# A change to a kernel

A Trainium2 kernel in raw Bass. Each change is traced through the code before it is run; then its result is given, and at the end why.

## The inputs

From the reference program:

~~~python
kernel_name = 'mk_conv_attn_hybrid_d2_conv_nhwc384_r4_77bb5d'
~~~

The reference program's inputs, by name, type and shape:

~~~text
x: float32 [8, 32, 32, 96]
L0_conv_Wg: float32 [96, 8]
L0_conv_bg: float32 [8]
L0_conv_W1: float32 [8, 96, 384]
L0_conv_b1: float32 [8, 384]
L0_conv_W2: float32 [8, 384, 96]
L0_conv_b2: float32 [8, 96]
L1_attn_w_attn: float32 [288, 96]
L1_attn_b_attn: float32 [288]
L1_attn_w_proj: float32 [96, 96]
L1_attn_b_proj: float32 [96]
L1_ffn_gate_w: float32 [96, 4]
L1_ffn_gate_b: float32 [4]
L1_ffn_w1: float32 [4, 96, 384]
L1_ffn_b1: float32 [4, 384]
L1_ffn_w2: float32 [4, 384, 96]
L1_ffn_b2: float32 [4, 96]
~~~

## The kernel

This version passes the check below. Parts that the changes do not touch are left out, as marked.

~~~python
from collections import namedtuple
from contextlib import ExitStack
import concourse.bass as bass
from concourse import mybir
F32 = mybir.dt.float32
F16 = mybir.dt.float16
BF16 = mybir.dt.bfloat16
I32 = mybir.dt.int32
U32 = mybir.dt.uint32
ALU = mybir.AluOpType
ACT = mybir.ActivationFunctionType
AX = mybir.AxisListType.X
P = 128
NIMG, T, D = 8, 1024, 96
TT = T // P
CH = 512
NC = T // CH
TC = CH // P
HID = 384
HT = HID // P
EA, EC = 8, 4
NE = EA + EC
H, HD = 6, 16
TR = 3
ONE = D
WS = 64.0
MS = 256.0
MROW = 96
NEG = -1.0e30
GA, GC = NC * EA, NC * EC
MAXU = H * (TC + 2 * TC)
W1_PARTS = NE // 2
STEPS = 2 * (TC + 2 * TC)
SU = STEPS * TR
FIRST_LOOP = 3
HB = 3
ZEROS = 8
SLOTS_A, SLOTS_C = TC * GA, TC * (GC + 1)
class Count:
    def __init__(self):
        self.k = 0
    def value(self, times=1, plus=0):
        return self.k * times + plus
class Image:
    def __init__(self, it, off):
        self.it, self.off = it, off
    def value(self, per, k):
        return self.it * per + (self.off * per + k)
def wait(eng, sem, value):
# ... lines 50 to 64 stand in the diff
CHORES = {
    "x_load":       (1, 0),
    "x_turn":       (1, 1),
    "gn_stats":     (1, 0),
    "gn_mean":      (1, 1),
    "gn_spread":    (1, 1),
    "gn_apply":     (1, 0),
    "logits_a":     (1, 1),
    "exp_a":        (1, 0),
# ... lines 74 to 76 left out
    "ln1":          (0, 0),
    "ln1_apply":    (0, 0),
    "x1_turn":      (0, 1),
    "qk":           (0, 1),
    "val":          (-1, 1),
    "keep_x1":      (-1, 0),
    "max":          (-1, 0),
    "maxima":       (-1, 1),
    "sum_inverse":  (-2, 0),
    "normalise_y":  (-2, 0),
    "project":      (-2, 1),
    "ln2":          (-2, 0),
    "ln2_apply":    (-2, 0),
    "x2_turn":      (-2, 1),
    "logits_c":     (-2, 1),
    "exp_c":        (-2, 0),
    "route_c":      (-2, 0),
    "gates_c":      (-2, 1),
    "bias_c":       (-2, 1),
    "store":        (-2, 0),
# ... lines 97 to 103 left out
def placed(*items):
    at = {}
    for slot, chore, unit, *off in items:
        at.setdefault(slot, []).append((chore, unit, off[0] if off else CHORES[chore][0]))
    return at
def maxima_at(first, last, n0, n1):
    return [(slot, "max", n0 + k) for slot, ks in spread(n1 - n0, range(first, last + 1)).items() for k in ks]
VALUES = [(0, "val", 0), (2, "val", 1)]
TO_X2 = [(4, "sum_inverse", 0), (16, "normalise_y", 0), (17, "normalise_y", 1), (19, "project", 0),
         (21, "project", 1), (22, "ln2", 0), (23, "ln2", 1)]
KEEP = [(22, "keep_x1", 0)]
# ... lines 115 to 122 stand in the diff
FRONT = [(1, "x1_turn", 0), (3, "x1_turn", 1), (5, "qk", 0), (7, "qk", 1), (12, "qk", 2), (14, "qk", 3)]
SOFT = placed((0, "exp_a", 0), (0, "route_a", 0), (1, "route_a", 1), (2, "route_a", 2), (4, "store", 0),
              (10, "gates_a", 0), (20, "bias_a", 0), (22, "bias_a", 1), *FRONT)
MAX_A = 56
def schedule(it):
    if isinstance(it, int) and it == 0:
        first = [(0, "split_w2", 0), (1, "route_a", 0, 0), (1, "route_a", 1, 0), (1, "route_a", 2, 0),
                 (2, "split_w1", 1), (3, "gates_a", 0, 0), (4, "bias_a", 0, 0), (5, "bias_a", 1, 0),
                 (6, "split_w2", 1), (7, "x_load", 0)]
        first += [(8 + 2 * n, ("split_w1", "split_w2")[n % 2], 2 + n // 2) for n in range(2 * W1_PARTS - 4)]
        first += [(25 + n, "turn_watt", n) for n in range(3)] + [(29 + n, "turn_wp", n) for n in range(2)]
        first += [(32 + 2 * n, "zero", n) for n in range(ZEROS)]
        return placed(*first, *GN), placed((0, "gn_apply", 0)), placed()
    if isinstance(it, int) and it == 1:
        first = [(0, "logits_a", 0, 0), (0, "exp_a", 0, 0), (1, "route_a", 0, 0), (1, "route_a", 1, 0),
                 (2, "route_a", 2, 0), (4, "gates_a", 0, 0), (5, "bias_a", 0, 0), (6, "bias_a", 1, 0),
                 (7, "ln1", 0, -1), (8, "ln1", 1, -1), (8, "x_load", 0), (11, "ln1_apply", 0, -1),
                 (12, "ln1_apply", 1, -1)]
        first += [(14 + 2 * n, "x1_turn", n, -1) for n in range(NC)] + [(18 + 2 * n, "qk", n, -1) for n in range(2 * NC)]
# ... lines 142 to 167 stand in the diff
                   *maxima_at(3, SLOTS_A - 1, 0, MAX_A)),
            placed(*beside_c, *maxima_at(7, 24, MAX_A, MAXU), (26, "maxima", 0)), SOFT)
PROLOGUE = ["split_gate", "x_turn", "x_turn", "gn_stats", "gn_mean", "gn_spread", "split_w1", "gn_apply", "logits_a",
            "exp_a"]
def chores(it, phase, slot):
# ... lines 173 to 188 stand in the diff
        before = m.k
        chore(name, unit, b)
        m.k = before + CHORES[name][1]
def prologue(m, chore):
    for n, name in enumerate(PROLOGUE):
        run_chores(m, chore, [(name, n - 1 if name == "x_turn" else 0, Image(0, 0))])
MAX_UNITS = [(h, i, part) for h in range(H) for i in range(TT) for part in range(1 if i < TC else 2)]
SOFT_STEPS = [(t, c, j) for t in range(2) for c in range(NC) for j in range(TC * (c + 1))]
DIAGONAL = [n for n, (t, c, j) in enumerate(SOFT_STEPS) if j >= TC * c]
def build(nc, x, cWg, cbg, cW1, cb1, cW2, cb2, w_attn, b_attn, w_proj, b_proj,
          fWg, fbg, fW1, fb1, fW2, fb2, out):
    nc.disable_value_cache = True
    with ExitStack() as ctx:
# ... lines 202 to 222 left out
        group = sb("group", [D, D])
# ... lines 224 to 228 left out
        gst = sb("gst", [D, NC, 6])
# ... lines 230 to 235 left out
        xah = sb("xah", [ONE + 1, T], F16)
        xal = sb("xal", [ONE + 1, T], F16)
        acc = sb("acc", [P, TT, D])
# ... lines 239 to 242 left out
        class Routing:
            def __init__(self, n):
# ... lines 245 to 250 left out
                self.first = sb(f"first{n}", [P, TT, 8])
                self.second = sb(f"second{n}", [P, TT, 8])
# ... lines 253 to 281 left out
        xch = sb("xch", [ONE + 1, T], F16)
        xcl = sb("xcl", [ONE + 1, T], F16)
# ... lines 284 to 287 left out
        qs = sb("qs", [MROW + 2, H, T], F16)
        ks = sb("ks", [MROW + 2, H, T], F16)
        vaug = sb("vaug", [P, TT, H, 32])
        probs = sb("probs", [P, 3, TR, CH])
        qk_dram = nc.dram_tensor("qk_dram", (2, 2, D, T), F16, kind="Internal").ap()
        rsum_dram = nc.dram_tensor("rsum_dram", (H, T), F32, kind="Internal").ap()
        ps_u = [ctx.enter_context(nc.psum_tensor(f"ps_u{i}", [P, CH], F32)) for i in range(2)]
        ps_y = [ctx.enter_context(nc.psum_tensor(f"ps_y{i}", [P, CH], F32)) for i in range(2)]
# ... lines 296 to 303 stand in the diff
        wg_loaded, b2a_loaded, b2c_loaded = sem("wg_loaded"), sem("b2a_loaded"), sem("b2c_loaded")
        watt_loaded, wproj_loaded = sem("watt_loaded"), sem("wproj_loaded")
        w1_loaded = [sem(f"w1_loaded{i}") for i in range(W1_PARTS)]
        w2_loaded = [sem(f"w2_loaded{i}") for i in range(W1_PARTS)]
        zeroed = sem("zeroed")
        zeroed_late = sem("zeroed_late")
        consts = sem("consts")
        ident_ready = sem("ident_ready")
# ... lines 312 to 315 left out
        m_full, m_free = sem("m_full"), sem("m_free")
        up_full, h_ready = sem("up_full"), sem("h_ready")
        hl_ready = sem("hl_ready")
        y_full, y_free = sem("y_full"), sem("y_free")
        mx_full, mx_free = sem("mx_full"), sem("mx_free")
        s_full, p_ready = sem("s_full"), sem("p_ready")
        causal = sem("causal")
        pv_step = sem("pv_step")
        pv_free = sem("pv_free")
# ... lines 325 to 333 left out
        sub_c, exp_c, gates_c, gt_c = sem("sub_c"), sem("exp_c"), sem("gates_c"), sem("gt_c")
# ... lines 335 to 342 left out
        x2_ready, x1r_ready = sem("x2_ready"), sem("x1r_ready")
        xo_ready, out_done = sem("xo_ready"), sem("out_done")
        QK_DMAS = 2 * 3
        half = SU // 2
# ... lines 347 to 350 left out
        def _(sp):
            sp.dma_start(wg_raw[0:D, 0:EA], cWg).then_inc(wg_loaded, 16)
            sp.dma_start(wg_raw[D:D + 1, 0:EA], cbg.rearrange("(a e) -> a e", a=1)).then_inc(wg_loaded, 16)
            sp.dma_start(wg_raw[0:D, EA:NE], fWg).then_inc(wg_loaded, 16)
            sp.dma_start(wg_raw[D:D + 1, EA:NE], fbg.rearrange("(a e) -> a e", a=1)).then_inc(wg_loaded, 16)
            raw = w1_raw[:].rearrange("d (e f) -> d e f", e=NE)
            def load_w1(part):
                e = 2 * part
                w, b, e0 = (cW1, cb1, e) if e < EA else (fW1, fb1, e - EA)
# ... lines 360 to 363 left out
            def load_w2(part):
                e = 2 * part
                w, e0 = (cW2, e) if e < EA else (fW2, e - EA)
# ... lines 367 to 372 left out
            for t in range(TT):
                sp.dma_start(b2a[8 * t:8 * t + EA, t, :], cb2).then_inc(b2a_loaded, 16)
# ... lines 375 to 384 left out
            for t in range(TT):
                sp.dma_start(b2c[8 * t:8 * t + EC, t, :], fb2).then_inc(b2c_loaded, 16)
            sp.wait_ge(zeroed_late, 1)
            def keep_qk(s, b):
                wait(sp, qk_split, b.value(2, s + 1))
                for n, part in enumerate((qk_h, qk_l)):
                    sp.dma_start(qk_dram[n, s], part[:, s, :]).then_inc(qk_out, 16)
            def stack_qk(t, b):
                wait(sp, s_full, b.value(SU, (t - 1) * half))
                wait(sp, qk_out, b.value(64, 64))
                heads = slice(TR * t, TR * (t + 1))
                for s, (dst, parts) in enumerate(((qs, (0, 1, 0)), (ks, (0, 0, 1)))):
                    for n, part in enumerate(parts):
# ... lines 398 to 400 left out
            def stack_maxima(b):
                wait(sp, m_split, b.value(1, 1))
                for n, part in enumerate((mth, mtl)):
                    sp.dma_start(qs[MROW + n:MROW + n + 1, :, :].rearrange("a h (i q) -> a (h i) q", q=P),
                                 part[:]).then_inc(m_stacked, 16)
            def spread_sums(b):
                wait(sp, yt_ready, b.value(1, 1))
# ... lines 408 to 412 left out
                wait(sp, rsum_ready, b.value(1, 1))
                sp.dma_start(rsum_dram.rearrange("h (i q) -> (h i) q", q=P), rsum[:]).then_inc(rsum_out, 16)
                wait(sp, rsum_out, b.value(16, 16))
                for g in range(TR):
                    sp.dma_start(rb[32 * g:32 * g + 32, :, :], rsum_dram.rearrange("(t g) q -> g t q", g=TR)[g:g + 1]
                                 .partition_broadcast(32)).then_inc(rb_in, 16)
            def chore(name, k, b):
                if name == "qk" and k % NC == NC - 1:
                    keep_qk(k // NC, b)
                    if k // NC == 1:
                        for t in range(2):
# ... lines 424 to 431 stand in the diff
                for n in range(STEPS + 1):
                    for name, k, b in chores(it, 2, n):
                        chore(name, k, b)
                if attend:
                    spread_sums(Image(it, -1))
            walk(iteration)
        @block.gpsimd
        def _(pool):
# ... lines 440 to 445 left out
            g.memset(group[:], 1.0 / 3.0)
# ... lines 447 to 454 left out
            for tile, value in ((xah, 1.0), (xal, 0.0), (xbh, 1.0), (xbl, 0.0), (xch, 1.0), (xcl, 0.0)):
                g.memset(tile[ONE:ONE + 1, :], value)
            pool.drain()
            grouped = group[:].rearrange("p (a r) -> p a r", r=3)
# ... lines 459 to 469 left out
            def clear_future(n, b):
                pool.wait_ge(p_ready, b.value(SU, (n + 1) * TR))
# ... lines 472 to 485 left out
                g.tensor_tensor(dst, dst, power[:], ALU.pow)
                pool.drain()
                g.tensor_tensor(shift, shift, dst, ALU.mult).then_inc(done, 1)
            def chore(name, k, b):
                if name == "gn_spread":
                    rstd(grstd[:], gvar[:], gn_var, gn_rstd, b)
                if name == "ln1" and k == 1:
                    rstd_shift(rstd1[:], shift1[:], mv1, ln1_var, ln1_rstd, b)
# ... lines 494 to 501 stand in the diff
                            pool.wait_ge(h_ready, grp.value(HT, j + 1))
                            g.tensor_tensor(hidl[:, grp.k % HB, j, :], hid[:, j, :], hidh[:, grp.k % HB, j, :],
                                            ALU.subtract).then_inc(hl_ready, 1)
                        for name, k, b in chores(it, phase, slot):
                            chore(name, k, b)
                    if up:
                        grp.k += 1
                for n in range(STEPS + 1):
                    if attend and n in DIAGONAL:
                        clear_future(n, Image(it, -1))
                    for name, k, b in chores(it, 2, n):
                        chore(name, k, b)
            for name in PROLOGUE:
                chore(name, 0, Image(0, 0))
            walk(iteration)
        @block.tensor
        def _(pe):
# ... lines 519 to 521 left out
            def split(dst, wh, wl, xh, xl, moving_x):
                pairs = ((wh, xh), (wl, xh), (wh, xl))
                for n, (w, v) in enumerate(pairs):
                    a, b = (w, v) if moving_x else (v, w)
                    last = mm(dst, a, b, n == 0, n == 2)
                return last
            def shared():
                wait(pe, m_free, m.value())
                m.k += 1
            def turn(src, c):
                shared()
                for i in range(TC):
                    last = nc.tensor.transpose(ps_m[0:D, P * i:P * (i + 1)], src[:, TC * c + i, :], ident[:])
                last.then_inc(m_full, 1)
            def logits(xh, xl, e0, n):
                shared()
                for t in range(TT):
                    tok = slice(P * t, P * (t + 1))
                    last = split(ps_m[:, 8 * t:8 * t + n], wgh[:, e0:e0 + n], wgl[:, e0:e0 + n],
                                 xh[:, tok], xl[:, tok], False)
                last.then_inc(m_full, 1)
# ... lines 543 to 545 left out
                nc.tensor.transpose(ps_m[:, 0:P], r.gates[:].rearrange("p t e -> p (t e)"), ident[:]
                                    ).then_inc(m_full, 1)
            def bias2(r, b2, ready, b, c):
                pe.wait_ge(ready, b.value(1, 1))
                shared()
                mm(ps_m[:, 0:TC * D], r.gt[:],
                   b2[:, TC * c:TC * (c + 1), :].rearrange("p t d -> p (t d)")).then_inc(m_full, 1)
            def group_mean(part, b):
                pe.wait_ge(gn_in, b.value(2, part))
# ... lines 555 to 561 stand in the diff
                tok = slice(CH * c, CH * (c + 1))
                bank = ps_u[(HT * grp.k + j) % 2]
                split(bank[:], w1h[:, w], w1l[:, w], xh[:, tok], xl[:, tok], True).then_inc(up_full, 1)
            def second_layer(group, n, i):
                e = EA * group.moe + group.e
                out = ps_y[n % 2][:, D * i:D * (i + 1)]
                tok = slice(P * i, P * (i + 1))
                if i == 0:
                    pe.wait_ge(h_ready, HT * (n + 1))
                    wait(pe, y_free, n - 1)
                for j in range(HT):
                    for part in range(2):
                        mm(out, hidh[:, n % HB, j, tok], w2s[:, e * HT + j, part, :], j == 0 and part == 0, False)
                if i == 0:
                    pe.wait_ge(hl_ready, HT * (n + 1))
                for j in range(HT):
# ... lines 578 to 590 stand in the diff
                        pe.wait_ge(w1_ready, W1_PARTS)
                        pe.wait_ge(w2_ready, W1_PARTS)
                        pe.wait_ge(b2c_loaded, 16 * TT)
                        pe.wait_ge(consts, 1)
                        pe.wait_ge(watt_ready, 1)
                        pe.wait_ge(zeroed_late, 1)
                    for slot in slots:
                        j = slot % TC
                        if up and j < HT:
                            first_layer(it, up, j)
                        if older and j < 2:
                            second_layer(older, grp.k - 2, 2 + j)
                        if down and j >= 2:
# ... lines 604 to 611 stand in the diff
                            for i in (j - 2,) if up or j == 2 else (1, 2, 3):
                                second_layer(down, grp.k - 1, i)
                        run_chores(m, chore, chores(it, phase, slot))
                    older = down if up else None
                    if up:
                        grp.k += 1
            def qk(s, c, b):
                pe.wait_ge(xb_ready, b.value(NC, NC))
                w = slice(D * s, D * (s + 1))
# ... lines 621 to 623 left out
            def values(c):
                w = slice(2 * D, 3 * D)
                shared()
                for i in range(TC):
                    tok = slice(P * (TC * c + i), P * (TC * c + i + 1))
                    last = split(ps_m[:, D * i:D * (i + 1)], wqh[:, w], wql[:, w], xbh[:, tok], xbl[:, tok], False)
                last.then_inc(m_full, 1)
            def maximum(b, k):
                h, i, part = MAX_UNITS[k]
                if k == 0:
                    pe.wait_ge(qk_stacked[0], b.value(16 * QK_DMAS, 16 * QK_DMAS))
                    wait(pe, p_ready, b.value(SU, 0))
                if k == MAXU // 2:
                    pe.wait_ge(qk_stacked[1], b.value(16 * QK_DMAS, 16 * QK_DMAS))
                wait(pe, mx_free, b.value(MAXU, k - 2))
# ... lines 639 to 642 left out
                last = mm(bank[:, 0:w], qs[0:MROW, h, P * i:P * (i + 1)], ks[0:MROW, h, k0:k0 + w],
                          True, not diagonal)
                if diagonal:
                    last = mm(bank[:, w - P:w], identb[:], mask_q[:], False, True)
                last.then_inc(mx_full, 1)
# ... lines 648 to 651 left out
            def soft_scores(b, n):
# ... lines 653 to 655 left out
                for g in range(TR):
                    k = n * TR + g
                    if n == 0 and g == 0:
                        pe.wait_ge(m_stacked, b.value(32, 32))
                        pe.wait_ge(mx_free, b.value(MAXU, MAXU))
                    if k == len(ps_r):
                        pe.wait_ge(h_ready, grp.value(HT, 0))
                    if k >= len(soft_banks):
                        pe.wait_ge(p_ready, b.value(SU, k - len(soft_banks) + 1))
# ... lines 665 to 667 left out
            def soft_values(b, n):
# ... lines 669 to 674 left out
                else:
                    pe.wait_ge(p_ready, b.value(SU, (n + 1) * TR))
                if n == 0:
                    pe.wait_ge(v_ready, b.value(NC, NC))
                if j == 0:
                    wait(pe, pv_free, b.value(4, 2 * t + c - 1))
                for g in range(TR):
                    last = mm(ps_y[(2 * t + c) % 2][32 * g:32 * g + 32, off:off + w],
                              vaug[:, j, t * TR + g, :], probs[:, n % 3, g, 0:w],
                              j == 0, j == TC * (c + 1) - 1)
                last.then_inc(pv_step, 1)
            def softmax(it, b, attend, early):
                for n in range(STEPS + 2):
                    if n < STEPS and attend and not (early and n == 0):
                        soft_scores(b, n)
                    if n == 2 and attend:
                        wait(pe, y_free, grp.value())
                    if n > 1 and attend:
                        soft_values(b, n - 2)
                    run_chores(m, chore, chores(it, 2, n))
            def project(c):
                shared()
                for i in range(TC):
                    q = P * (TC * c + i)
                    for t in range(2):
                        last = mm(ps_m[:, D * i:D * (i + 1)], yt[:, t, q:q + P], wp[:, t, :], t == 0, t == 1)
                last.then_inc(m_full, 1)
            def chore(name, k, b):
# ... lines 703 to 706 left out
                if name in ("gn_mean", "gn_spread"):
                    if name == "gn_mean" and isinstance(b.value(1, 0), int) and b.value(1, 0) == 0:
                        pe.wait_ge(zeroed, 1)
                    group_mean(1 if name == "gn_mean" else 2, b)
                if name == "logits_a":
                    if isinstance(b.value(1, 0), int) and b.value(1, 0) == 0:
                        pe.wait_ge(wg_ready, 1)
                    pe.wait_ge(xt_free, b.value(1, 1))
                    logits(xah, xal, 0, EA)
# ... lines 716 to 719 left out
                if name == "x1_turn":
                    pe.wait_ge(xn1_ready, b.value(NC, k + 1))
                    turn(xn1, k)
                if name == "qk":
                    qk(k // NC, k % NC, b)
                if name == "val":
# ... lines 726 to 728 left out
                if name == "maxima":
                    maxima_turn(b)
                if name == "project":
                    pe.wait_ge(yn_ready, b.value(2, 2))
                    project(k)
                if name == "x2_turn":
                    pe.wait_ge(xn2_ready, b.value(NC, k + 1))
                    turn(xn2, k)
                if name == "logits_c":
                    pe.wait_ge(xc_ready, b.value(NC, NC))
                    logits(*operand_c(b), EA, EC)
                if name == "gates_c":
                    gates_turn(rc_, gates_c, b)
                if name == "bias_c":
                    bias2(rc_, b2c, gt_c, b, k)
                if name == "turn_watt":
                    if k == 0:
                        pe.wait_ge(watt_loaded, 32)
                    shared()
                    nc.tensor.transpose(ps_m[0:D, 0:D], watt[:, k, :], ident[0:D, 0:D]).then_inc(m_full, 1)
                if name == "turn_wp":
                    if k == 0:
                        pe.wait_ge(wproj_loaded, 48)
# ... lines 752 to 762 stand in the diff
            pe.wait_ge(b2a_loaded, 16 * TT)
            walk(iteration)
        @block.scalar
# ... lines 766 to 773 stand in the diff
                            act.wait_ge(up_full, grp.value(HT, j + 1))
                            if j == 0:
                                wait(act, y_full, grp.value(1, 1 - HB))
                            wait(act, hl_ready, grp.value(HT, j + 1 - HT))
                            bank = ps_u[(HT * grp.k + j) % 2]
                            a.activation(hid[:, j, :], bank[:], ACT.Gelu, scale=1.0 / WS)
                            a.activation(hidh[:, grp.k % HB, j, :], bank[:], ACT.Gelu, scale=1.0 / WS
                                         ).then_inc(h_ready, 1)
                        run_chores(m, chore, chores(it, phase, slot))
                    if up:
                        grp.k += 1
# ... lines 785 to 787 left out
            def ln_apply(dst, src, rstd, shift, got, ready, b, half):
                if half == 0:
                    act.wait_ge(got, b.value(1, 1))
                for t in range(TC * half, TC * (half + 1)):
                    last = a.activation(dst[:, t, :], src[:, t, :], ACT.Identity, bias=shift[:, t:t + 1],
                                        scale=rstd[:, t:t + 1])
                last.then_inc(ready, 1)
            def x_load(b):
                wait(act, acc_ready, b.value(1, 0))
                act.dma_start(xin[:], x_d[b.value(1, 0)]).then_inc(x_loaded, 16)
            def store(b):
                act.wait_ge(xo_ready, b.value(1, 1))
                act.dma_start(out_d[b.value(1, 0)], xo[:]).then_inc(out_done, 16)
            def softmax(it, b, attend):
                for n in range(STEPS + 1):
                    if attend and n < STEPS:
                        t, c, j = SOFT_STEPS[n]
                        w = CH * (c + 1) - max(CH * c, P * j)
                        if n < 3:
                            wait(act, pv_step, b.value(STEPS, 0))
                        else:
                            act.wait_ge(pv_step, b.value(STEPS, n - 2))
                        for g in range(TR):
                            k = n * TR + g
                            act.wait_ge(s_full, b.value(SU, k + 1))
                            a.activation(probs[:, n % 3, g, 0:w], soft_bank(k)[:, 0:w], ACT.Exp,
                                         scale=float(HD) ** -0.5).then_inc(p_ready, 1)
                    run_chores(m, chore, chores(it, 2, n))
            def chore(name, k, b):
                if name == "x_load":
                    x_load(b)
                if name == "x_turn":
                    if k == 0:
                        wait(act, xt_free, b.value(1, 0))
# ... lines 822 to 824 left out
                if name in ("x1_turn", "x2_turn", "qk"):
                    c = k % NC
                    high, unscale = {"x1_turn": (xbh[0:D, :], 1.0), "x2_turn": (operand_c(b)[0][0:D, :], 1.0),
                                     "qk": (qk_h[:, k // NC, :], 1.0 / WS)}[name]
                    if name == "x1_turn" and k == 0:
                        wait(act, v_ready, b.value(NC, 0))
                    if name == "qk" and k == 0:
                        wait(act, qk_out, b.value(64, 0))
# ... lines 833 to 836 left out
                if name == "ln1_apply":
                    ln_apply(xn1, x1, rstd1, shift1, ln1_rstd, xn1_ready, b, k)
                if name == "ln2_apply":
                    ln_apply(xn2, x2, rstd2, shift2, ln2_rstd, xn2_ready, b, k)
                if name == "exp_a":
                    exponentials(ra, sub_a, exp_a, EA, b)
                if name == "exp_c":
                    exponentials(rc_, sub_c, exp_c, EC, b)
                if name == "val":
                    if k == 0:
                        wait(act, pv_step, b.value(STEPS, 0))
                        if isinstance(b.value(1, 0), int) and b.value(1, 0) == 0:
# ... lines 849 to 851 left out
                    a.activation(vaug[:, TC * k:TC * (k + 1), :, 0:HD],
                                 ps_m[:, 0:TC * D].rearrange("p (t h d) -> p t h d", t=TC, h=H),
                                 ACT.Copy, scale=1.0 / WS)
                    act.drain().then_inc(m_free, 1)
                    act.nop().then_inc(v_ready, 1)
                if name == "keep_x1":
                    wait(act, x2_ready, b.value(1, 0))
                    act.wait_ge(ln1_var, b.value(1, 1))
# ... lines 860 to 867 stand in the diff
            walk(iteration)
            act.wait_ge(out_done, 16 * NIMG)
        @block.vector
        def _(dve):
            m, grp = Count(), Count()
            his = Count()
            v = nc.vector
            def split(hi, lo, src, scale):
# ... lines 876 to 888 left out
            def split_turned(xh, xl, c, ready):
                tok = slice(CH * c, CH * (c + 1))
                low_part(xl[0:D, tok], xh[0:D, tok], 1.0)
# ... lines 892 to 900 left out
            def top_two(r):
                for dst, n in ((r.first, 0), (r.second, 1)):
                    v.tensor_tensor(dst[:], expert[:], r.idx[:, :, n:n + 1].to_broadcast([P, TT, 8]), ALU.is_equal)
                dve.drain()
                v.tensor_tensor(r.first[:], r.first[:], r.second[:], ALU.add)
# ... lines 906 to 926 left out
            def combine(group, out):
                r, c, e = (ra, rc_)[group.moe], group.c, group.e
                dve.wait_ge(y_full, grp.value(1, 1))
                wait(dve, y_free, grp.value())
                for i in range(TC):
                    t = TC * c + i
                    last = v.scalar_tensor_tensor(out=out[:, t, :], in0=ps_y[grp.k % 2][:, D * i:D * (i + 1)],
                                                  scalar=r.gates[:, t, e:e + 1], in1=acc[:, t, :],
# ... lines 935 to 959 stand in the diff
                    v.bn_stats(st[:, t, :], src[:, t, :])
                dve.drain()
                for t in tiles:
                    v.bn_aggr(mv[:, t, :], st[:, t, :])
                if half == 1:
                    dve.drain().then_inc(ready, 1)
            def split_qk(s, c, b):
                if s == 0 and c == 0:
                    wait(dve, qk_out, b.value(64, 0))
                tok = slice(CH * c, CH * (c + 1))
                low_part(qk_l[:, s, tok], qk_h[:, s, tok], 1.0 / WS)
                if c == NC - 1:
                    dve.drain().then_inc(qk_split, 1)
            def maximum(b, k):
                h, i, part = MAX_UNITS[k]
                w = min(CH, P * (i + 1) - CH * part)
                if k == 0 and isinstance(b.value(1, 0), int) and b.value(1, 0) == 0:
                    dve.wait_ge(zeroed_late, 1)
                dve.wait_ge(mx_full, b.value(MAXU, k + 1))
                v.tensor_reduce(mpart[:, h, i, part:part + 1], ps_r[k % 3][:, 0:w], AX, ALU.max
                                ).then_inc(mx_free, 1)
            def maxima(b):
# ... lines 982 to 984 left out
                wait(dve, m_stacked, b.value(32, 0))
# ... lines 986 to 988 left out
            def softmax(it, b, attend):
                ends = {TC: 0, TC + 2 * TC: 1, TC + 3 * TC: 2, 2 * (TC + 2 * TC): 3}
                for n in range(STEPS + 2):
                    run_chores(m, chore, chores(it, 2, n))
                    if attend and n - 1 in ends:
                        t, c = ends[n - 1] // NC, ends[n - 1] % NC
                        dve.wait_ge(pv_step, b.value(STEPS, n - 1))
                        v.tensor_copy(yt[:, t, CH * c:CH * (c + 1)], ps_y[ends[n - 1] % 2][0:D, :]).then_inc(pv_free, 1)
                if attend:
                    dve.drain().then_inc(yt_ready, 1)
            def chore(name, k, b):
                tiles = slice(TC * k, TC * (k + 1))
# ... lines 1001 to 1036 left out
                if name == "gn_stats":
                    dve.wait_ge(m_free, m.value())
                    for c in range(NC):
# ... lines 1040 to 1054 left out
                if name == "gn_apply":
# ... lines 1056 to 1058 left out
                    v.tensor_copy(xah[0:D, :], xt[:])
                    dve.drain()
                    v.tensor_tensor(xal[0:D, :], xt[:], xah[0:D, :], ALU.subtract).then_inc(xt_free, 1)
                if name == "logits_a":
                    scores(ra, EA, sub_a)
# ... lines 1064 to 1067 left out
                if name == "route_a" and k == 2:
# ... lines 1069 to 1071 left out
                    v.tensor_tensor(ra.prob[:], ra.ex[:], ra.first[:], ALU.mult)
                    dve.drain()
                    normalise(ra, ra.gates[:, 0:TT, :], ra.prob[:], EA, 0.0, WS).then_inc(gates_a, 1)
                if name == "gates_a":
                    gates_out(ra, gt_a, b)
                if name == "bias_a":
                    shared()
                    v.tensor_tensor(acc[:, tiles, :], ps_m[:, 0:TC * D].rearrange("p (t d) -> p t d", t=TC),
                                    xin[:, tiles, :], ALU.add).then_inc(m_free, 1)
                    if k == NC - 1:
                        dve.drain().then_inc(acc_ready, 1)
                if name == "ln1":
                    dve.drain()
                    ln_stats(x1, mv1, ln1_var, k)
                if name == "x1_turn":
                    if k == 0:
                        wait(dve, v_ready, b.value(NC, 0))
                    split_turned(xbh, xbl, k, xb_ready)
                if name == "qk":
                    split_qk(k // NC, k % NC, b)
                if name == "max":
                    maximum(b, k)
                if name == "maxima":
                    maxima(b)
                if name == "sum_inverse":
                    wait(dve, rsum_out, b.value(16, 0))
                    dve.wait_ge(sums_in, b.value(16 * H, 16 * H))
                    v.reciprocal(rsum[:], sums[:]).then_inc(rsum_ready, 1)
                if name == "normalise_y":
                    dve.wait_ge(rb_in, b.value(16 * TR, 16 * TR))
                    v.tensor_tensor(yt[:, k, :], yt[:, k, :], rb[:, k, :], ALU.mult).then_inc(yn_ready, 1)
                if name == "project":
                    if k == 0:
                        dve.wait_ge(x1r_ready, b.value(1, 1))
                    shared()
                    v.tensor_tensor(x2[:, tiles, :], ps_m[:, 0:TC * D].rearrange("p (t d) -> p t d", t=TC),
                                    x1r[:, tiles, :], ALU.add).then_inc(m_free, 1)
                    if k == NC - 1:
                        dve.drain().then_inc(x2_ready, 1)
                if name == "ln2":
                    ln_stats(x2, mv2, ln2_var, k)
                if name == "x2_turn":
                    split_turned(*operand_c(b), k, xc_ready)
                if name == "logits_c":
                    scores(rc_, EC, sub_c)
                if name == "route_c" and k == 0:
                    dve.wait_ge(exp_c, b.value(1, 1))
                    normalise(rc_, rc_.prob[:, :, 0:EC], rc_.ex[:, :, 0:EC], EC, 0.0, 1.0)
                    dve.drain()
                if name == "route_c" and k == 1:
                    largest(rc_, rc_.prob)
                if name == "route_c" and k == 2:
                    largest_at(rc_, rc_.prob)
                if name == "route_c" and k == 3:
                    top_two(rc_)
                    dve.drain()
                    v.tensor_tensor(rc_.ex[:, :, 0:EC], rc_.prob[:, :, 0:EC], rc_.first[:, :, 0:EC], ALU.mult)
                    dve.drain()
                    normalise(rc_, rc_.gates[:, 0:TT, 0:EC], rc_.ex[:, :, 0:EC], EC, 1e-9, WS).then_inc(gates_c, 1)
                if name == "gates_c":
                    gates_out(rc_, gt_c, b)
                if name == "bias_c":
                    dve.drain()
                    shared()
                    v.tensor_tensor(acc[:, tiles, :], ps_m[:, 0:TC * D].rearrange("p (t d) -> p t d", t=TC),
# ... lines 1137 to 1144 stand in the diff
_INS = ['x', 'L0_conv_Wg', 'L0_conv_bg', 'L0_conv_W1', 'L0_conv_b1', 'L0_conv_W2', 'L0_conv_b2',
        'L1_attn_w_attn', 'L1_attn_b_attn', 'L1_attn_w_proj', 'L1_attn_b_proj',
        'L1_ffn_gate_w', 'L1_ffn_gate_b', 'L1_ffn_w1', 'L1_ffn_b1', 'L1_ffn_w2', 'L1_ffn_b2']
def kernel(**inputs):
    import numpy as _np
    import concourse.bacc as _bacc
    from concourse import mybir as _mybir
    from concourse.bass_utils import run_bass_kernel_spmd as _run
# ... lines 1153 to 1158 left out
    args.append(nc.dram_tensor("out_dram", (NIMG, 32, 32, D), _mybir.dt.float32, kind="ExternalOutput").ap())
# ... lines 1160 to 1162 left out
~~~

## The check

Each version is built for the chip and then run in the instruction-level simulator with its race detector on. The run must end, and the outputs must be finite and agree with the reference within bounds. A version can fail by a data race, a semaphore race, a deadlock, NaN or inf, wrong values, a read of memory that it has not written, or a refusal by the build. The simulator fills memory that was never written with NaN and refuses most reads of bytes that still belong to an earlier tile.

## Change 1, to the kernel above

~~~diff
--- before.py
+++ after.py
@@ -50,15 +50,8 @@
     if not isinstance(value, int) or value > 0:
         eng.wait_ge(sem, value)
 def walk(iteration):
-    for it in range(FIRST_LOOP):
-        iteration(it, True, it >= 1, it >= 2)
-    for it in range(FIRST_LOOP, NIMG):
-        iteration(it, True, True, True)
-    iteration(NIMG, False, True, False)
-    iteration(NIMG + 1, False, False, True)
-    iteration(NIMG + 2, False, False, True)
-def image_c(it):
-    return Image(it, -3 if isinstance(it, int) and it > NIMG else -2)
+    for it in range(NIMG + 2):
+        iteration(it, 1 <= it <= NIMG)
 def spread(n, slots):
     slots = list(slots)
     return {s: range(n * i // len(slots), n * (i + 1) // len(slots)) for i, s in enumerate(slots)}
@@ -115,8 +108,6 @@
 TO_C = [(27, "ln2_apply", 0), (28, "ln2_apply", 1), (31, "x2_turn", 0), (33, "x2_turn", 1), (35, "logits_c", 0),
         (37, "exp_c", 0)]
 ROUTE_C = [(38, "route_c", 0), (40, "route_c", 1), (42, "route_c", 2), (45, "route_c", 3), (48, "gates_c", 0)]
-ROUTE_C_LATE = [(0, "route_c", 0), (0, "route_c", 1), (1, "route_c", 2), (1, "route_c", 3), (4, "gates_c", 0),
-                (5, "bias_c", 0), (6, "bias_c", 1)]
 GN = [(39, "x_turn", 0), (42, "x_turn", 1), (54, "gn_stats", 0), (56, "gn_mean", 0), (61, "gn_spread", 0)]
 GN_LATE = [(0, "gn_apply", 0), (1, "ln1", 0), (1, "ln1", 1), (2, "logits_a", 0), (4, "ln1_apply", 0),
            (4, "ln1_apply", 1)]
@@ -142,26 +133,28 @@
         return (placed(*first, (26, "val", 0), (28, "val", 1), (29, "keep_x1", 0),
                        *maxima_at(32, SLOTS_A - 1, 0, MAXU), *GN),
                 placed(*GN_LATE, (3, "maxima", 0)), SOFT)
-    if isinstance(it, int) and it == NIMG:
-        return (placed(*VALUES, (16, "sum_inverse", 0), (34, "normalise_y", 0), (35, "normalise_y", 1),
-                       (37, "project", 0), (40, "project", 1), (41, "keep_x1", 0),
-                       *maxima_at(3, SLOTS_A - 1, 0, MAXU)),
-                placed((0, "maxima", 0)),
-                placed((0, "ln2", 0), (1, "ln2", 1), (4, "ln2_apply", 0), (5, "ln2_apply", 1), (6, "x2_turn", 0),
-                       (8, "x2_turn", 1), (11, "logits_c", 0), (12, "exp_c", 0), (13, "route_c", 0),
-                       (14, "route_c", 1), (15, "route_c", 2), (16, "route_c", 3), (21, "gates_c", 0)))
-    if isinstance(it, int) and it == NIMG + 1:
+    if it == NIMG - 1:
+        return (placed(*VALUES, *TO_X2, *KEEP, *TO_C, *ROUTE_C, *maxima_at(3, SLOTS_A - 1, 0, MAXU)),
+                placed((0, "maxima", 0), (0, "ln1", 0), (0, "ln1", 1), (1, "ln1_apply", 0), (1, "ln1_apply", 1)),
+                placed(*FRONT))
+    if it == NIMG:
         return (placed(),
-                placed((1, "bias_c", 0, -3), (4, "bias_c", 1, -3), (5, "sum_inverse", 0), (14, "normalise_y", 0),
-                       (15, "normalise_y", 1), (16, "project", 0), (18, "project", 1), (19, "ln2", 0),
-                       (20, "ln2", 1), (25, "ln2_apply", 0), (26, "ln2_apply", 1), (28, "x2_turn", 0),
-                       (30, "x2_turn", 1)),
-                placed((0, "store", 0, -3)))
-    if isinstance(it, int) and it == NIMG + 2:
+                placed((0, "val", 0), (1, "bias_c", 0, -3), (3, "val", 1), (4, "sum_inverse", 0), (6, "bias_c", 1, -3),
+                       (12, "normalise_y", 0), (13, "normalise_y", 1), (14, "project", 0), (16, "project", 1),
+                       (17, "ln2", 0), (18, "ln2", 1), (19, "keep_x1", 0), (22, "ln2_apply", 0), (23, "ln2_apply", 1),
+                       (25, "x2_turn", 0), (27, "x2_turn", 1), (29, "logits_c", 0), (31, "exp_c", 0),
+                       (33, "route_c", 0), (34, "route_c", 1), (35, "route_c", 2), (38, "route_c", 3),
+                       (39, "store", 0, -3), (39, "gates_c", 0), (40, "bias_c", 0), (44, "bias_c", 1),
+                       *maxima_at(2, 43, 0, MAXU), (45, "maxima", 0)),
+                placed())
+    if it == NIMG + 1:
         return (placed(),
-                placed((0, "logits_c", 0, -3), (0, "exp_c", 0, -3),
-                       *((slot, name, unit, -3) for slot, name, unit in ROUTE_C_LATE)),
-                placed((0, "store", 0, -3)))
+                placed((3, "sum_inverse", 0), (7, "normalise_y", 0), (8, "normalise_y", 1), (9, "project", 0),
+                       (10, "project", 1), (10, "ln2", 0), (11, "ln2", 1), (12, "ln2_apply", 0), (13, "ln2_apply", 1),
+                       (14, "x2_turn", 0), (15, "x2_turn", 1), (17, "logits_c", 0), (18, "exp_c", 0),
+                       (19, "route_c", 0), (20, "route_c", 1), (21, "route_c", 2), (22, "route_c", 3),
+                       (23, "store", 0, -3), (23, "gates_c", 0), (24, "bias_c", 0), (26, "bias_c", 1)),
+                placed((0, "store", 0)))
     beside_c = [(1, "bias_c", 0), (5, "ln1", 0), (6, "bias_c", 1), (6, "ln1", 1), (10, "ln1_apply", 0),
                 (11, "ln1_apply", 1), (13, "gn_apply", 0), (18, "logits_a", 0)]
     return (placed((1, "x_load", 0), *VALUES, *TO_X2, *KEEP, *TO_C, *ROUTE_C, *GN,
@@ -173,16 +166,26 @@
     for name, unit, off in schedule(it)[phase].get(slot, ()):
         if off is None or not isinstance(it, int) or 0 <= it + off < NIMG:
             yield name, unit, Image(it, off or 0)
-Group = namedtuple("Group", "moe c e")
-def rounds(moe_a, moe_c):
-    groups = [Group(0, c, e) for c in range(NC) for e in range(EA)] * moe_a
-    groups += [Group(1, c, e) for c in range(NC) for e in range(EC)] * moe_c
-    if not moe_a:
+Group = namedtuple("Group", "moe c e b")
+def groups_of(it):
+    def dense(b, cs):
+        return [Group(1, c, e, b) for c in cs for e in range(EC)]
+    first = [Group(0, c, e, it) for c in range(NC) for e in range(EA)] if it < NIMG else []
+    if it == NIMG:
+        return first, dense(NIMG - 3, range(NC)) + dense(NIMG - 2, (0,))
+    if it == NIMG + 1:
+        return first, dense(NIMG - 2, (1,)) + dense(NIMG - 1, range(NC))
+    return first, dense(it - 2, range(NC)) if 2 <= it < NIMG - 1 else []
+def rounds(it):
+    first, second = groups_of(it)
+    groups = first + second
+    if not first:
         yield None, None, 0, range(SLOTS_A)
-    for n, (up, down) in enumerate(zip(groups + [None], [None] + groups) if groups else ()):
-        phase, g = (0, n) if moe_a and n < GA + (not moe_c) else (1, n - GA * moe_a)
-        yield up, down, phase, range(TC * g, TC * (g + 1))
-    if not moe_c:
+    for n, (up, down) in enumerate(zip(groups + [None], [None] + groups)):
+        late = second and n >= len(first)
+        g = n - len(first) if late else n
+        yield up, down, 1 if late else 0, range(TC * g, TC * (g + 1))
+    if not second:
         yield None, None, 1, range(SLOTS_C)
 def run_chores(m, chore, some):
     for name, unit, b in some:
@@ -296,8 +299,7 @@
         ps_r = [ctx.enter_context(nc.psum_tensor(f"ps_r{i}", [P, CH], F32)) for i in range(3)]
         ps_m = ctx.enter_context(nc.psum_tensor("ps_m", [P, CH], F32))
         def operand_c(b):
-            last = isinstance(b.value(1, 0), int) and b.value(1, 0) == NIMG - 1
-            return (xah, xal) if last else (xch, xcl)
+            return (xah, xal) if b.value(1, 0) == NIMG - 2 else (xch, xcl)
         soft_banks = ps_r + ps_u
         def soft_bank(k):
             return soft_banks[k % len(soft_banks)]
@@ -424,8 +426,8 @@
                             stack_qk(t, b)
                 if name == "maxima":
                     stack_maxima(b)
-            def iteration(it, moe_a, attend, moe_c):
-                for _, _, phase, slots in rounds(moe_a, moe_c):
+            def iteration(it, attend):
+                for _, _, phase, slots in rounds(it):
                     for slot in slots:
                         for name, k, b in chores(it, phase, slot):
                             chore(name, k, b)
@@ -494,8 +496,8 @@
                 if name == "ln2" and k == 1:
                     rstd_shift(rstd2[:], shift2[:], mv2, ln2_var, ln2_rstd, b)
             grp = Count()
-            def iteration(it, moe_a, attend, moe_c):
-                for up, _, phase, slots in rounds(moe_a, moe_c):
+            def iteration(it, attend):
+                for up, _, phase, slots in rounds(it):
                     for slot in slots:
                         j = slot % TC
                         if up and j < HT:
@@ -555,7 +557,7 @@
                 shared()
                 mm(ps_m[0:D, 0:1], group[:], gmv[:, 0:1] if part == 1 else gspread[:]).then_inc(m_full, 1)
             def first_layer(it, group, j):
-                xh, xl = (xah, xal) if group.moe == 0 else operand_c(image_c(it))
+                xh, xl = (xah, xal) if group.moe == 0 else operand_c(Image(group.b, 0))
                 e, c = EA * group.moe + group.e, group.c
                 wait(pe, h_ready, grp.value(HT, j - 1))
                 w = slice((e * HT + j) * P, (e * HT + j + 1) * P)
@@ -578,13 +580,13 @@
                     last = mm(out, hidl[:, n % HB, j, tok], w2s[:, e * HT + j, 0, :], False, j == HT - 1)
                 if i == TC - 1:
                     last.then_inc(y_full, 1)
-            def moes(it, moe_a, moe_c, early):
+            def moes(it, early):
                 starts = isinstance(it, int) and it == 0
                 first = True
                 older = None
-                if moe_a:
+                if it < NIMG:
                     pe.wait_ge(xt_free, Image(it, 0).value(1, 1))
-                for up, down, phase, slots in rounds(moe_a, moe_c):
+                for up, down, phase, slots in rounds(it):
                     if starts and up and up.c == 0 and up.e % 2 == 0:
                         pe.wait_ge(w1_ready, up.e // 2 + 1)
                     if starts and phase == 1:
@@ -604,8 +606,7 @@
                             if j == 2 and early and not up:
                                 soft_scores(Image(it, -1), 0)
                             if first:
-                                if not (isinstance(it, int) and it > NIMG + 1):
-                                    wait(pe, pv_free, Image(it, -2).value(4, 4))
+                                wait(pe, pv_free, Image(it, -2).value(4, 4))
                                 first = False
                             if starts and j == 2 and down.c == 0 and down.e % 2 == 0:
                                 pe.wait_ge(w2_ready, down.e // 2 + 1)
@@ -752,11 +753,10 @@
                     shared()
                     nc.tensor.transpose(ps_m[0:D, 0:D], wpad[:, k, :, :].rearrange("o g d -> o (g d)"),
                                         ident[0:D, 0:D]).then_inc(m_full, 1)
-            def iteration(it, moe_a, attend, moe_c):
-                if not (isinstance(it, int) and it > NIMG + 1):
-                    wait(pe, p_ready, Image(it, -2).value(SU, SU))
-                early = moe_a and attend and moe_c
-                moes(it, moe_a, moe_c, early)
+            def iteration(it, attend):
+                wait(pe, p_ready, Image(it, -2).value(SU, SU))
+                early = attend and len(groups_of(it)[1]) > 0
+                moes(it, early)
                 softmax(it, Image(it, -1), attend, early)
             pe.wait_ge(ident_ready, 1)
             prologue(m, chore)
@@ -766,8 +766,8 @@
         def _(act):
             m, grp = Count(), Count()
             a = nc.scalar
-            def moes(it, moe_a, moe_c):
-                for up, _, phase, slots in rounds(moe_a, moe_c):
+            def moes(it):
+                for up, _, phase, slots in rounds(it):
                     for slot in slots:
                         j = slot % TC
                         if up and j < HT:
@@ -860,8 +860,8 @@
                     a.activation(x1r[:], x1[:], ACT.Copy).then_inc(x1r_ready, 1)
                 if name == "store":
                     store(b)
-            def iteration(it, moe_a, attend, moe_c):
-                moes(it, moe_a, moe_c)
+            def iteration(it, attend):
+                moes(it)
                 softmax(it, Image(it, -1), attend)
             x_load(Image(0, 0))
             prologue(m, chore)
@@ -935,25 +935,25 @@
                                                   op0=ALU.mult, op1=ALU.add)
                 last.then_inc(y_free, 1)
                 grp.k += 1
-            def combined(it, group):
+            def combined(group):
                 last = group.e == (EA, EC)[group.moe] - 1
                 if last and group.c == 0 and group.moe == 0:
-                    wait(dve, x1r_ready, Image(it, 0).value(1, 0))
+                    wait(dve, x1r_ready, group.b)
                 if last and group.c == 0 and group.moe == 1:
-                    wait(dve, out_done, image_c(it).value(16, 0))
+                    wait(dve, out_done, 16 * group.b)
                 combine(group, (x1, xo)[group.moe] if last else acc)
-            def moes(it, moe_a, moe_c):
+                if last and group.c == NC - 1 and group.moe == 1:
+                    dve.drain().then_inc(xo_ready, 1)
+            def moes(it):
                 older = None
-                for up, down, phase, slots in rounds(moe_a, moe_c):
+                for up, down, phase, slots in rounds(it):
                     for slot in slots:
                         run_chores(m, chore, chores(it, phase, slot))
                         if older and slot % TC == 1:
-                            combined(it, older)
+                            combined(older)
                     if down and not up:
-                        combined(it, down)
+                        combined(down)
                     older = down if up else None
-                if moe_c:
-                    dve.drain().then_inc(xo_ready, 1)
             def ln_stats(src, mv, ready, half):
                 tiles = range(TC * half, TC * (half + 1))
                 for t in tiles:
@@ -1137,8 +1137,8 @@
                                     x2[:, tiles, :], ALU.add).then_inc(m_free, 1)
                     if k == NC - 1:
                         dve.drain()
-            def iteration(it, moe_a, attend, moe_c):
-                moes(it, moe_a, moe_c)
+            def iteration(it, attend):
+                moes(it)
                 softmax(it, Image(it, -1), attend)
             prologue(m, chore)
             walk(iteration)
~~~

### Trace

1. Hunks, in order.
- `walk`: iterations 0..9 in place of 0..10. `attend` holds for 1..8.
- `ROUTE_C_LATE` is removed.
- `schedule`: new tables for it=7, 8 and 9. They place `val`, `max`, `x2_turn`, `route_c`, `bias_c` and `store`, and touch vaug, ps_r, ps_m, xah/xch, rc_, acc and xo.
- `Group` gains `b`. `groups_of` and `rounds` move dense groups: it=7 has none, it=8 has image 5 (8 groups) and image 6 c=0 (4), it=9 has image 6 c=1 (4) and image 7 (8).
- `operand_c`: image 6 uses xah/xal, the others xch/xcl.
- The SP, Pool, PE, ACT and DVE loops take the new signature. PE waits unconditionally on p_ready and pv_free.
- `combined` uses `group.b`. The xo_ready drain moves to the last dense group of each image.

2. Slot arithmetic. Group g of a phase is up in slots 4g..4g+3 and down in 4g+4..4g+7. DVE combines it as `older` at slot 4g+9, after that slot's chores, except for the final group. For it=8: image 5 g=0..7 is combined at slots 9..37, image 6 g=8 at 41, g=11 after slot 51. For it=9: image 6 c=1 at 9..21, image 7 g=4 at 25.

3. Is xah free for image 6? Its reads for image 7's conv groups are issued in it=7. The image 6 `x2_turn` comes at it=8 slots 25 and 27, so ps_m is filled by a later PE instruction before the copies out of it. PE `logits_c` at slot 29 waits `xc_ready`, ahead of the first image 6 dense group at slot 32. That closes. Image 7 rewrites xch at it=9 slots 14-15, after image 5's groups ended in it=8.

4. At it=9, does `first_layer` for image 7 at slot 16 precede the `xc_ready` wait of `logits_c` at slot 17? Yes, but it reads only c=0 tokens. `x2_turn` 1 at slot 15 went through `shared()`, which waits for the m_free of turn 0. The instruction in `split_turned` that carries m_free is left out, so nothing is concluded against it. From slot 17 on the full wait has passed.

5. Are the gates overwritten early? `route_c` 3 writes rc_.gates at it=8 slot 38, and image 5's last combine is at slot 37. At it=9 it is slot 22 against a last image 6 combine at slot 21. Both are in DVE order with reads first. The transposed gates change at slots 39 and 23, after the older bias chores (6, and 44 of it=8).

6. xo and stores. Image 5: xo_ready reaches 6 after the combine at slot 37, store at slot 39. Image 6's first xo write waits `out_done` 96. Image 6's last combine is at it=9 slot 21, store at 23. Image 7's c=0 last group (g=7, slot 37) waits 112, which the slot 23 store supplies. The final store is in phase 2, with xo_ready 8. No cycle appears.

7. Attention waits. PE at it=9 waits pv_free 32 and p_ready 8·SU, both produced by image 7's softmax in it=8. In it=8 `early` is true: `soft_scores` runs at slot 50 and needs m_stacked, whose `maxima` chore is at slot 45. `keep_x1` at slot 19 needs x2_ready 7, given by image 6's `project` at slot 16. These are satisfiable.

8. acc between `bias_c` and the combine. `bias_c` begins with `dve.drain()`, then writes `acc[:, tiles, :]` with `.then_inc(m_free, 1)`, then has `if k == NC - 1: dve.drain()`. With NC=2, unit 0 has no drain behind it. Before the change a typical iteration had unit 0 at slot 1, unit 1 (two drains) at slot 6 and the first combine at slot 9, so unit 0's write was fenced by unit 1's drains.

9. The new positions for image 6: unit 0 at it=8 slot 40, unit 1 at slot 44, and g=8 (c=0, e=0) combined at slot 41. That combine reads `in1=acc[:, t, :]` for t=0..3, exactly the tiles just written. Is there a wait between?
- `dve.wait_ge(y_full, 41's group)`: PE increments it at slot 41 in `second_layer(..., 3)`. PE next calls `shared()`, the only printed consumer of this m_free, at slot 44. So y_full does not depend on the add.
- `wait(dve, y_free, grp.value())` asks for the previous combine, issued at slot 37, before the add.
- The `max` chores: 72 units over slots 2..43 put unit 65 at slot 40 and 66, 67 at slot 41. PE's maximum 67 waits for 65 reduces of this image, i.e. units 0..64. Unit 64 is at slot 39, before the add. So mx_full does not cover it either.
No drain lies between. Three reduces do intervene, which could hide stale bytes in timing, but they give no completion order.

10. The it=9 placement is starker. `bias_c` 0 for image 7 is at slot 24, `bias_c` 1 at 26, and g=4 of it=9 (image 7, c=0, e=0) is combined at slot 25. No `max` chore exists. The DVE order is: add into acc tiles 0..3, wait y_full, wait y_free for the slot 21 combine, then `scalar_tensor_tensor` reading acc tile 0. PE's y_full at slot 25 precedes its next `shared()` at 26, so it cannot carry the add's m_free.

11. Does queue order on VectorE protect this read? Does not stand as a bare need: the Trainium skill, on the DRAIN you cannot avoid, states that VectorE's automatic pipeline flush does not make a same-engine read-after-write safe, and that a semaphore removed the staleness in measurement (an intervening op also did). The kernel fits that: `combine` waits on its own y_free before rereading acc, and xah's write is followed by `dve.drain()` before its read. The same combine also writes acc back, so write-after-write is unordered too when it is not the expert's last.

12. Other acc uses: bias unit 1 at slots 44 and 26 is drained on both sides and precedes the c=1 combines. Image 5's biases at slots 1 and 6 keep the old safe pattern. In it=7, `ln1` at phase 1 slot 0 opens with `dve.drain()` after x1's final combine.

13. Weighing: semaphore totals, operand switches and stores close, so a hang is unlikely. The unfenced acc write-to-read pairs follow from static order on every schedule, first at it=8 slots 40-41, then at it=9 slots 24-25. A race detector should report a data race there before output values are compared. The remaining doubt is whether the detector accepts same-engine order.

Verdict before the run: it fails with a data race (chance of passing: 13 in 100).

### Result

The version failed with a data race.

~~~text
RaceCondition: Single-core race (core 0)
READ(acc) without proper synchronization with prior op WRITE(acc) which is DVE instruction #2262, but this READ is only synchronized with DVE instructions through #2261.
Prior Instruction I-25098 : DVE TensorTensor wait:S[m_full]>=195 out=[dt.float32@acc_set:[[768, 128], [1, 384]]] in=[dt.float32@ps_m_set:[[512, 128], [1, 384]], dt.float32@x2_set:[[768, 128], [1, 384]]] op=AluOpType.add  update:S[m_free]++1
Current Instruction I-25107 : DVE TensorScalarPtr wait:S[y_free]>=176 out=[dt.float32@acc_set:[[768, 128], [1, 96]]] in=[dt.float32@ps_y0_set:[[512, 128], [1, 96]], dt.float32@gatesc_set:[[128, 128], [1, 1]], dt.float32@acc_set:[[768, 128], [1, 96]]] op0=AluOpType.mult reverse0=False op1=AluOpType.add reverse1=False apply_transpose=False is_tensor_scalar_addr=False is_scalar_tensor_tensor=True is_tensor_tensor_scan=False negate_second_output=False 
~~~

## Trying a fix

Step 9 found this pair; step 10 names its twin. Prior #2262 is `bias_c` 0's add into `acc`, 384 columns; the current `scalar_tensor_tensor` reads 96 of them, and its y_free wait at 176 reaches only #2261. A completion fence must follow unit 0's add too.

~~~diff
--- before.py
+++ after.py
@@ -1136,6 +1136,5 @@
                     v.tensor_tensor(acc[:, tiles, :], ps_m[:, 0:TC * D].rearrange("p (t d) -> p t d", t=TC),
                                     x2[:, tiles, :], ALU.add).then_inc(m_free, 1)
-                    if k == NC - 1:
-                        dve.drain()
+                    dve.drain()
             def iteration(it, attend):
                 moes(it)
~~~

Every `bias_c` add now completes before the next VectorE instruction, which closes slots 40 to 41 of it=8 and 24 to 25 of it=9. No semaphore count or buffer changes, and a drain waits only for earlier VectorE work, so it adds no cycle. The risk is a second fault in the tail tables that the first one hid, above all around the image 7 `x2_turn` at it=9, where `first_layer` starts before the full `xc_ready` wait and rests on left-out lines. Chance of passing: 86 in 100.

The patched version passed the check.

The run confirms that the unconditional `dve.drain()` clears both pairs and that the forecast's feared second fault is absent under the check; the patched version was not run on a chip. It cures the fault and keeps every new placement. "`y_free` wait at 176 reaches only #2261" is false: it counts the slot 37 combine, which later instructions separate from #2261. `bias_a` has the same conditional drain, safe where placed.

## Why change 1 failed

A VectorE write needs a completion fence before a VectorE read of the same bytes. The rule comes from the message and from the Trainium skill, whose VectorE page says that the automatic flush does not make a same-engine read-after-write safe. Before the change, unit 1's drains stood between unit 0's add and the first combine.

Chip harm is unclear: stale data was measured in a writer's last columns and vanished with one intervening op; at it=9 none intervenes, but tile 0 is read first.

The trace in hindsight. The forecast was right. Steps 8 and 9 decided it. One detail is false: step 4 says that from slot 17 on the full `xc_ready` wait has passed, but PE calls `first_layer` before `run_chores` in each slot, so slot 17's `first_layer` also precedes `logits_c`'s wait and only slot 18 onward follows it. That call too reads only c=0 tokens, and the verdict does not rest on it. Step 4 left the `m_free` increment of `split_turned` open because its lines are left out; the verdict did not use it. The result settles the doubt in step 13: the checker does not accept queue order alone between a VectorE write and a later VectorE read of the same bytes. The pair in step 10 is the same fault; the patched version still has that placement, but its unconditional drain now stands behind the slot 24 add.

To carry over. When a schedule change moves a chore, list the drains and semaphore waits that used to order its VectorE write before the next VectorE read of those bytes, those of neighbouring chores included. Where no other drain or wait orders them, a drain conditional on the last unit protects the earlier units only while the last unit runs before their reader.
